# A change to a kernel

A Trainium2 kernel in raw Bass. Each change is traced through the code before it is run; then its result is given, and at the end why.

## The kernel

This version passes the check below. Parts that the changes do not touch are left out, as marked.

~~~python
from contextlib import ExitStack
import concourse.bass as bass
import numpy as np
from concourse import mybir
ALU = mybir.AluOpType
ACT = mybir.ActivationFunctionType
F32 = mybir.dt.float32
F32R = mybir.dt.float32r
BF16 = mybir.dt.bfloat16
I32 = mybir.dt.int32
U16 = mybir.dt.uint16
U32 = mybir.dt.uint32
X = mybir.AxisListType.X
P = 128
D = 256
DC = D // P
TOK = 1024
TILES = TOK // P
BATCHES = 2
BT = TILES // BATCHES
SEQ = BT * P
E = 32
TOP_K = 6
F_EXP = 176
F_SH = 352
CAP = 2 * (TOK * TOP_K // E)
SLOTS = E * CAP
ST = 2
MAIN = ST * P
assert CAP == MAIN + P
MOST_FULL = min(E, (TOK * TOP_K) // (MAIN + 1))
ROW = 296
# ... lines 33 to 35 left out
ROUNDS = (MOST_FULL + 7) // 8
F_HALF = F_EXP // 2
GU = 2 * F_EXP
F_TAIL = P // 2
F_MAIN = F_EXP - F_TAIL
assert F_HALF < F_MAIN <= P and F_TAIL < F_MAIN
RING = 3
OUTS = 4
# ... lines 44 to 51 left out
HD = 128
# ... lines 53 to 56 left out
CH = 4
# ... lines 58 to 80 left out
def program(nc, x_in, w_qkv_a, b_qkv_a, w_out_a, b_out_a, w_qkv_b, w_out_b, q_scale, k_scale, w_router,
            w_shared, w_gate_up, w_down, identity_in, before_in, rope_in, mask_in, slot_rows, expert_out, out):
    with ExitStack() as ctx:
        token_rows = nc.dram_tensor("token_rows", (SLOTS, ROW), F32, kind="Internal").ap()
# ... lines 85 to 91 left out
        x_tok = sb("x_tok", [P, TILES, D])
# ... lines 93 to 96 left out
        halves = sb("halves", [P, 2, DC * WB], F32R)
        raw = sb("raw", [P, 2, DC * GU + 2 * D])
        identity = sb("identity", [P, P])
        before = sb("before", [P, 2, P], BF16)
# ... lines 101 to 118 left out
        pool_turn = sb("pool_turn", [P, 1])
# ... lines 120 to 143 left out
        assert at <= OVER
# ... lines 145 to 150 left out
        qkT, at = part(at, 2 * DC, SEQ)
        v_a, at = part(at, BT, D)
        p_a, at = part(at, 2, SEQ)
        pT_a, at = part(at, BT, SEQ)
        ctxT, at = part(at, DC, SEQ)
        b_out_sb, at = part(at, D)
        at = 9728
        route, at = part(at, 6, TILES, E)
        gated, at = part(at, 2, SEQ)
        hid, at = part(at, 2, SEQ)
        yT, at = part(at, DC, TOK)
        rows_out = yT.rearrange("p c n -> p (c n)").rearrange("p (k m d) -> p k m d", k=OUTS, m=ST)
        odd_sums = yT.rearrange("p c n -> p (c n)").rearrange("p (i d) -> p i d", i=TILES)
        rows_in, at = part(at, 2, ST, ROW)
        third_raw, at = part(at, DC * GU + 2 * D)
        gates, at = part(at, E + 1, ST)
# ... lines 167 to 173 stand in the diff
        zeros = over[:, OVER - ZERO:OVER]
        picked = sb("picked", [P, TILES, E], BF16)
        expert_ids = sb("expert_ids", [P, E])
        fuller = sb("fuller", [P, 2, E])
        full_top = sb("full_top", [P, 8 * ROUNDS])
        full_ids = sb("full_ids", [P, 8 * ROUNDS], I32)
        full_count = sb("full_count", [P, 1], I32)
        top_ids = sb("top_ids", [P, TILES, 8], U32)
        slot_ids = sb("slot_ids", [P, TILES, TOP_K], U32)
        row_ids = sb("row_ids", [P, E + 1, ST], U32)
        unfilled = sb("unfilled", [P, E, ST + 1])
        third_id = sb("third_id", [P, 1], U32)
        slot_of = sb("slot_of", [P, ST + 1])
        bank = [ctx.enter_context(nc.psum_tensor(f"bank{k}", [P, 512], F32)) for k in range(8)]
# ... lines 188 to 193 left out
        wb_loaded = sem("wb_loaded")
# ... lines 195 to 200 left out
        sums_loaded = [sem(f"sums_loaded{b}") for b in range(BATCHES)]
        def phase(prefix, names):
            return {n: sem(f"{prefix}_{n}") for n in names.split()}
# ... lines 204 to 223 left out
        def split(t, n):
            return t.rearrange("p (c n) -> p c n", c=n)
# ... lines 226 to 243 left out
        def normalising(steps, first, ready, place=BT, n=BT):
            tiles = [x_tok[:, bass.ds(first + i, 1), :].rearrange("p o d -> p (o d)") for i in range(n)]
# ... lines 246 to 254 left out
            for i in range(n):
                yield nc.vector.tensor_scalar(xn[:, place + i, 0:D], tiles[i], mean_var[:, i, 0:1],
                                              row_rstd[:, 0, i:i + 1], ALU.subtract, ALU.mult).then_inc(ready, 1)
# ... lines 258 to 285 left out
        (we_hi, we_lo), at = places(2, at, DC * GU)
# ... lines 287 to 300 left out
        def natural(weights):
            by_half = weights[:, 0:DC * GU].rearrange("p (c k n) -> p c k n", c=DC, k=2)
            return by_half[:, :, :, 0:F_MAIN], by_half[:, :, :, F_MAIN:F_EXP]
        def sorted_parts(weights):
            return [t.rearrange("p (c k n) -> p c k n", c=DC, k=2)
                    for t in (weights[:, 0:2 * DC * F_MAIN], weights[:, 2 * DC * F_MAIN:DC * GU])]
        def down_pieces(w, of):
            more = F_MAIN - F_HALF
            return ((w[0:F_HALF, 0:D], of[:, 0:D]), (w[F_HALF:F_MAIN, 0:D], of[0:more, D:2 * D]),
                    (w[0:F_TAIL, D:2 * D], of[more:F_HALF, D:2 * D]))
        def shared_loads(sp, s, first=0, end=SHT):
            for j in range(first, end):
                if j >= 2:
                    sp.wait_ge(s["whi"], j - 1)
                    sp.wait_ge(s["wlo"], j - 1)
                sp.dma_start(raw[:, j % 2, 0:SW], w_shared[j]).then_inc((s["raw0"], s["raw1"])[j % 2], 16)
        rows_of = token_rows.rearrange("(e r) d -> e r d", r=CAP)
        def expert_traffic(sp, layer, sums):
# ... lines 319 to 323 left out
            def gate_up(e):
                if e >= RING:
                    sp.wait_ge(s["ewlo"], e - RING + 1)
                elif e < 2:
                    sp.wait_ge(s["wlo"], e + 2)
                sp.dma_start(weights_in[e % RING][:, 0:DC * GU], w_gate_up[e]).then_inc(gus[e % RING], 16)
            def down(e):
                if e >= RING:
                    sp.wait_ge(s["dn_mm"], e - RING + 1)
# ... lines 333 to 335 left out
                for to, of in down_pieces(w, w_down[e]):
                    sp.dma_start(to, of).then_inc(dns[e % RING], 16)
            def rows(e):
                if e >= 2:
                    sp.wait_ge(s["t_mm"], e - 1)
                    sp.wait_ge(s["taken"], e - 1)
                sp.dma_start(rows_in[:, e % 2].rearrange("p m d -> p (m d)"), row_view[e]).then_inc(ins[e % 2], 16)
            for e in range(2):
                gate_up(e)
                down(e)
            if layer == 0:
                sp.wait_ge(cleared, CLEARED)
            gate_up(2)
            down(2)
            sp.wait_ge(sent, 16 * TILES * TOP_K * (layer + 1))
# ... lines 351 to 353 left out
            sp.dma_start(sums[0][0:TOK, :].rearrange("(i p) d -> p i d", p=P), x_tok[:, :, :]) \
                .then_inc(x_stored, 16)
            for e in range(2, 4):
                rows(e)
                gate_up(e + 1)
            for e in range(4, E + 1):
                if e < E:
                    rows(e)
                if e + 1 < E:
                    gate_up(e + 1)
                if e > 4:
# ... lines 365 to 376 stand in the diff
            sp.dma_start(x_tok[:, 0:BT, :], xv[0]).then_inc(x_loaded, 16)
            sp.dma_start(identity[:, :], identity_in).then_inc(x_loaded, 16)
            sp.dma_start(w_raw_a[:, :, :], w_qkv_a.rearrange("(c p) n -> p c n", p=P)).then_inc(wa_loaded, 16)
            sp.dma_start(b_qkv_sb[:, :], b_qkv_a).then_inc(wa_loaded, 16)
            sp.dma_start(x_tok[:, BT:TILES, :], xv[1]).then_inc(const_loaded, 16)
            sp.dma_start(w_out_a_sb[:, :, :], w_out_a.rearrange("(c p) n -> p c n", p=P)) \
                .then_inc(wo_a_loaded, 16)
            sp.dma_start(b_out_sb, b_out_a.partition_broadcast(P)).then_inc(wo_a_loaded, 16)
            sp.dma_start(before[:, :, :].bitcast(U16), before_in).then_inc(const_loaded, 16)
            sp.dma_start(mask[:, :, :], mask_in).then_inc(const_loaded, 16)
# ... lines 387 to 392 left out
            none = zeros[:, 0:TOK * D // P]
            for _, odd in (sums_0, sums_1):
                sp.dma_start(odd[0:TOK, :].rearrange("(p m) d -> p (m d)", p=P), none).then_inc(cleared, 16)
            sp.dma_start(w_out_b_sb[:, :, :], w_out_b.rearrange("n p d -> p n d")).then_inc(wb_loaded, 16)
            shared_loads(sp, f[0], end=2)
            sp.wait_ge(a["x"], 2 * BATCHES)
# ... lines 399 to 409 left out
            sp.wait_ge(f[1]["routed"], PLACES)
# ... lines 411 to 414 left out
            for b in range(BATCHES):
                sp.wait_ge(x_summed, BATCHES + b + 1)
                sp.dma_start(out[b * SEQ:(b + 1) * SEQ, :].rearrange("(i p) d -> p i d", p=P),
                             x_tok[:, BT * b:BT * (b + 1), :]).then_inc(x_stored, 16)
            sp.wait_ge(x_stored, 16 * (2 + BATCHES))
        def attention_a_pe(pe):
            pe.wait_ge(x_loaded, 32)
            with pe.Fori(0, BATCHES) as b:
                pe.wait_ge(a["xn"], BT * b + BT)
                transpose_batch(a["xnT"])
                pe.wait_ge(a["whi"], 1)
# ... lines 426 to 476 left out
        def count_earlier(pe, s, k):
            first, n = s.groups[k]
            pe.wait_ge(s["routed"], PICKS + PLACES * k)
            for i in range(first, first + n):
                to = s.counts_in[k][:, (i - first) * E:(i - first + 1) * E]
# ... lines 482 to 489 left out
        def logits_by_token(pe, s, k):
            first, n = s.groups[k]
# ... lines 492 to 497 left out
        def turn_pair(pe, s, k):
            first, n = s.groups[k]
            to = bank[k + 1]
# ... lines 501 to 505 left out
        def route_pe(pe, s, first_xn):
            pe.wait_ge(const_loaded, 64)
            pe.wait_ge(a["wlo"], 2)
            for hb in range(BATCHES):
                if hb == 0:
                    pe.wait_ge(first_xn, BT * (BATCHES + 1))
# ... lines 512 to 532 left out
        def ffn_pe(pe, layer):
# ... lines 534 to 536 left out
            def up(j, h):
                u = 2 * j + h
                tok = slice(h * SEQ, (h + 1) * SEQ)
                if h == 0:
                    pe.wait_ge(s["whi"], j + 1)
                    pe.wait_ge(s["wlo"], j + 1)
                if u == 1 and layer == 0:
                    pe.wait_ge(s["routed"], LOGITS + PLACES)
# ... lines 545 to 580 left out
            for u in range(1, 2 * SHT):
                up(u // 2, u % 2)
                if layer and u == 2:
                    pe.wait_ge(s["routed"], LOGITS + 2 * PLACES)
# ... lines 585 to 598 left out
            def turn_rows(e):
                pe.wait_ge((s["in0"], s["in1"])[e % 2], 16 * (e // 2) + 16)
                if e < 2:
                    pe.wait_ge(s["x"], TILES // 2)
                else:
                    pe.wait_ge(s["tlo"], e - 1)
                for c in range(DC):
                    for m in range(ST):
                        last = nc.tensor.transpose(bank[e % 2][:, c * MAIN + m * P:c * MAIN + (m + 1) * P],
                                                   rows_in[:, e % 2, m, c * P:(c + 1) * P], identity[:, :])
                last.then_inc(s["t_mm"], 1)
# ... lines 610 to 615 left out
            def gate_up(e):
                par = e % 2
                pe.wait_ge(s["whi"], e + SHT + 1)
                pe.wait_ge(s["ewlo"], e + 1)
                pe.wait_ge(s["thi"], e + 1)
                pe.wait_ge(s["tlo"], e + 1)
                if e >= 2:
                    pe.wait_ge(s["h"], e - 1)
                hidden_part(bank[2 + par][0:F_MAIN, 0:MAIN], par, 0, MAIN)
                hidden_part(bank[2 + par][:, MAIN:2 * MAIN], par, 2, MAIN).then_inc(s["eg_mm"], 1)
                hidden_part(bank[4 + par][0:F_MAIN, 0:MAIN], par, 1, MAIN).then_inc(s["eu_mm"], 1)
            def down_rows(e):
                par = e % 2
                w = weights_in[e % RING][:, DC * GU:]
                pe.wait_ge((s["dn0"], s["dn1"], s["dn2"])[e % RING], 48 * (e // RING) + 48)
                if e == 0:
                    pe.wait_ge(s["zeroed"], 2)
                pe.wait_ge(s["h"], e + 1)
                if e >= 2:
                    pe.wait_ge(s["copied"], ST * (e - 1))
                for m in range(ST):
                    of = slice(m * D, (m + 1) * D)
                    x = slice(m * P, (m + 1) * P)
                    nc.tensor.matmul(bank[6 + par][:, of], h_sb[0:F_MAIN, par, x], w[0:F_MAIN, 0:D], start=True, stop=False)
                    x = slice(MAIN + m * P, MAIN + (m + 1) * P)
                    last = nc.tensor.matmul(bank[6 + par][:, of], h_sb[0:F_MAIN, par, x], w[0:F_MAIN, D:2 * D],
                                            start=False, stop=True)
# ... lines 643 to 654 stand in the diff
                for c in range(DC):
# ... lines 656 to 680 stand in the diff
            pe.wait_ge(bb["wlo"], 2 * DC)
            pe.wait_ge(wb_loaded, 32)
            def batch_transposes(b):
                pe.wait_ge(bb["xn"], BT * b + BT)
                if b:
                    pe.wait_ge(bb["v"], K_CHUNKS * BT * b)
                transpose_batch(bb["xnT"])
            s = f[1]
            def turn_first():
                pe.wait_ge(bb["xn"], BT * (BATCHES + 1))
# ... lines 691 to 709 left out
            def project(t, c):
                n = CHUNKS * t + c
                if t == TILES - 1:
                    if c < DC:
                        pe.wait_ge(s["turned"], c + 1)
                    elif c == 2:
                        pe.wait_ge(s["routed"], LOGITS)
# ... lines 717 to 733 left out
            def transposed(t, m):
# ... lines 735 to 744 left out
                last.then_inc(bb["t_mm"], 1)
# ... lines 746 to 796 left out
            for t in range(TILES):
                more = t + 1 < TILES
# ... lines 799 to 843 left out
        def attention_a_act(act):
            act.wait_ge(wa_loaded, 32)
            nc.scalar.activation(wa_hi, w_raw_a, ACT.Copy).then_inc(a["whi"], 1)
            act.wait_ge(const_loaded, 64)
            nc.scalar.activation(wr_hi[:, :, :], w_raw_router, ACT.Copy).then_inc(a["whi"], 1)
            with act.Fori(0, BATCHES) as b:
                for c in range(DC):
                    act.wait_ge(a["xnT"], DC * b + c + 1)
                    nc.scalar.activation(xT_hi[:, c, 0:SEQ], bank[c][:, :], ACT.Copy).then_inc(a["xhi"], 1)
# ... lines 853 to 856 left out
                def exponentials(q):
# ... lines 858 to 860 left out
                    nc.scalar.activation(p_a[:, q % 2, :], bank[SCORE_BANKS[q]][:, :], ACT.Exp, bias=nb[:, q, 0:1],
                                         scale=1.0 / 16.0, accum_out=lsum[:, q, 0:1]).then_inc(a["exp"], 1)
                def copy_probs(q):
                    act.wait_ge(a["pt_mm"], BT * b + q + 1)
                    nc.scalar.activation(pT_a[:, :, q * P:(q + 1) * P], split(bank[2 + q % 2][:, :], BT),
                                         ACT.Copy).then_inc(a["pt"], 1)
# ... lines 867 to 875 left out
        def shared_weights_act(act, s, j):
# ... lines 877 to 879 left out
            nc.scalar.activation(wf_hi[:, j % 2, :], raw[:, j % 2, 0:SW], ACT.Copy).then_inc(s["whi"], 1)
        def route_exponentials(act, s, k):
            act.wait_ge(s["routed"], LOGITS + PLACES * k)
            nc.scalar.activation(s.routes[k][:, 1], s.routes[k][:, 0], ACT.Exp).then_inc(routed_exp, 1)
        def round_pair(act, s, k):
            first, n = s.groups[k]
# ... lines 886 to 888 left out
        def ffn_act(act, layer):
            s = f[layer]
            def split_tokens(hb):
# ... lines 892 to 896 left out
                nc.scalar.activation(hid[:, hb, :], bank[6 + hb][:, :], ACT.Copy).then_inc(s["logitT"], 1)
# ... lines 898 to 906 left out
            for u in range(2 * SHT):
# ... lines 908 to 911 left out
                nc.scalar.activation(gated[:, h, :], bank[4 + 3 * h][:, :], ACT.Silu).then_inc(s["silu"], 1)
# ... lines 913 to 917 left out
                nc.scalar.activation(h_hi[:, h, :], hid[:, h, :], ACT.Copy).then_inc(s["hhi"], 1)
# ... lines 919 to 922 left out
            for h in range(2):
                act.wait_ge(s["d_mm"], s.earlier["d_mm"] + 2 * (SHT - 1) + h + 1)
                nc.scalar.activation(yT[:, 0, h * SEQ:(h + 1) * SEQ], bank[2 * h][:, :], ACT.Copy) \
                    .then_inc(s["y0"], 1)
            def split_gate_up(e):
                act.wait_ge((s["gu0"], s["gu1"], s["gu2"])[e % RING], 16 * (e // RING) + 16)
                if e >= 2:
                    act.wait_ge(s["eu_mm"], e - 1)
                for to, of in zip(sorted_parts(we_hi[:, e % 2]), natural(weights_in[e % RING])):
                    last = nc.scalar.activation(to, of, ACT.Copy)
                last.then_inc(s["whi"], 1)
            def split_rows(e):
                act.wait_ge(s["t_mm"], e + 1)
                if e >= 2:
                    act.wait_ge(s["eu_mm"], e - 1)
                nc.scalar.activation(xe_hi[:, e % 2, :], bank[e % 2][:, :], ACT.Copy).then_inc(s["thi"], 1)
            def silu(e):
                act.wait_ge(s["eg_mm"], e + 1)
                if e == 0:
                    act.wait_ge(x_stored, 16 * (layer + 1))
                if e >= 2:
                    act.wait_ge(s["h"], e - 1)
                nc.scalar.activation(gate_sb[:, e % 2, :], bank[2 + e % 2][:, :], ACT.Silu).then_inc(s["gate"], 1)
            def copy_result(e):
                par = e % 2
                act.wait_ge(s["dn_mm"], e + 1)
                act.wait_ge(s["taken"], e + 1)
                if e >= OUTS:
                    act.wait_ge((s["out0"], s["out1"])[par], 16 * ST * ((e - OUTS) // 2 + 1))
# ... lines 952 to 957 stand in the diff
            split_rows(1)
# ... lines 959 to 970 stand in the diff
                for to, of in zip(sorted_parts(we_hi[:, 0]), natural(landed)):
                    last = nc.scalar.activation(to, of, ACT.Copy)
                last.then_inc(s["whi"], 1)
            def more_rows(j):
                act.wait_ge(s["t_mm"], j + (E + 1))
                both = split(xe_hi[:, 0, :], DC)
                nc.scalar.activation(both[:, :, 0:P], split(bank[0][:, :], DC)[:, :, 0:P], ACT.Copy) \
                    .then_inc(s["thi"], 1)
            def more_down(j):
# ... lines 980 to 1008 stand in the diff
        def attention_b_act(act):
            act.wait_ge(wb_loaded, 32)
            w_raw = split(w_raw_b, DC)
            for c in range(DC):
                nc.scalar.activation(halves[:, 0, c * WB:(c + 1) * WB], w_raw[:, c, 0:WB], ACT.Copy) \
                    .then_inc(bb["whi"], 1)
                nc.scalar.activation(wb(0, c, CHUNKS - 1), w_raw[:, c, WB:QKV_B], ACT.Copy).then_inc(bb["whi"], 1)
            KQ = K_CHUNKS + Q_CHUNKS
            def round_rows(b):
                for c in range(DC):
                    act.wait_ge(bb["xnT"], DC * b + c + 1)
                    nc.scalar.activation(xT_hi[:, c, 0:SEQ], bank[c][:, :], ACT.Copy).then_inc(bb["xhi"], 1)
            def square(t, c):
                act.wait_ge(bb["proj"], CHUNKS * t + c + 1)
                src = bank[c % 2][:, :]
                if c < KQ:
# ... lines 1025 to 1027 left out
                    for h in range(CH):
                        of = slice(h * HD, (h + 1) * HD)
# ... lines 1030 to 1032 left out
                else:
                    k = (c - KQ) * CH * HD
                    nc.scalar.activation(v_b[:, t % 3, k:k + CH * HD], src, ACT.Copy).then_inc(bb["v"], 1)
            def copy_transposed(t, m):
                c = T_ORDER[m]
                act.wait_ge(bb["t_mm"], KQ * t + m + 1)
# ... lines 1039 to 1042 left out
                nc.scalar.activation(dst, split(bank[2][:, :], CH), ACT.Copy).then_inc(bb["t"], 1)
            def exponentials(t, g):
# ... lines 1045 to 1049 left out
                for h in range(2):
                    last = nc.scalar.activation(p_b[:, n % 2, h, keys], s_b[:, n % 2, h, keys], ACT.Exp,
                                                bias=nb[:, n % 4, h:h + 1],
                                                scale=rqs[:, t % 2, 2 * g + h:2 * g + h + 1],
                                                accum_out=lsum[:, n % 4, h:h + 1])
                last.then_inc(bb["exp"], 1)
            def copy_probs(t, g):
# ... lines 1057 to 1061 left out
                nc.scalar.activation(pT_b[:, n % 2, k, :], split(bank[3][:, :], 2)[:, k, :],
                                     ACT.Copy).then_inc(bb["pt"], 1)
            def copy_encoded(t, g):
# ... lines 1065 to 1067 left out
                nc.scalar.activation(encT[:, 2 * g:2 * g + 2, :], split(bank[7][:, 0:D], 2),
                                     ACT.Copy).then_inc(bb["e"], 1)
# ... lines 1070 to 1076 left out
            for t in range(TILES):
                more = t + 1 < TILES
                for g in range(NKV):
                    if g == 0 and more and (t + 1) % BT == 0:
                        round_rows((t + 1) // BT)
                    if g == 0 and t == TILES - 2:
                        for c in range(DC):
                            act.wait_ge(s["xnT"], c + 1)
                            nc.scalar.activation(early_xT[:, c, :], bank[c][:, :], ACT.Copy).then_inc(s["turned"], 1)
# ... lines 1086 to 1122 left out
        def attention_a_dve(dve):
            dve.wait_ge(x_loaded, 32)
            normalise(Steps(dve, a["step"]), 0, a["xn"])
            dve.wait_ge(a["whi"], 1)
            nc.vector.tensor_tensor(wa_lo, w_raw_a, wa_hi.bitcast(F32), ALU.subtract).then_inc(a["wlo"], 1)
            dve.wait_ge(const_loaded, 64)
            dve.wait_ge(a["whi"], 2)
            nc.vector.tensor_tensor(wr_lo[:, :, :], w_raw_router, wr_hi[:, :, :].bitcast(F32), ALU.subtract) \
                .then_inc(a["wlo"], 1)
            with dve.Fori(0, BATCHES) as b:
# ... lines 1133 to 1160 left out
                for k in range(2):
                    dve.wait_ge(a["o_mm"], 2 * b + k + 1)
                    xt = x_tok[:, bass.ds(BT * b + 2 * k, 2), :]
                    nc.vector.tensor_tensor(xt, xt, split(bank[6 + k][:, :], 2), ALU.add).then_inc(a["x"], 1)
                assert steps.n == STEPS_A, steps.n
        def add_sums(dve, layer, b):
            dve.wait_ge(sums_loaded[b], 32 * (layer + 1))
            xt = x_tok[:, BT * b:BT * (b + 1), :]
            nc.vector.tensor_tensor(xt, xt, odd_sums[:, BT * b:BT * (b + 1), :], ALU.add).then_inc(x_summed, 1)
        def shared_weights_dve(s, j):
            nc.vector.wait_ge(s["whi"], j + 1)
            nc.vector.tensor_tensor(wf_lo[:, j % 2, :], raw[:, j % 2, 0:SW],
                                    wf_hi[:, j % 2, :].bitcast(F32), ALU.subtract).then_inc(s["wlo"], 1)
        def rest_of_pair(dve, s, k):
            first, n = s.groups[k]
# ... lines 1176 to 1179 left out
        def choosing(dve, s, steps, k):
            first, n = s.groups[k]
            tiles = range(first, first + n)
# ... lines 1183 to 1187 left out
            yield nc.vector.tensor_tensor(r[:, 0], s.logits_in[k], spread(small[:, 0, of], E), ALU.subtract) \
                .then_inc(s["routed"], 1)
# ... lines 1190 to 1212 left out
            yield nc.vector.tensor_tensor(picked[:, of, :], r[:, 3], r[:, 4], ALU.add).then_inc(s["routed"], 1)
# ... lines 1214 to 1223 left out
            yield nc.vector.tensor_tensor(xn[:, place:place + n, D:ID], r[:, 2], spread(small[:, 2, of], E),
                                          ALU.mult).then_inc(s["routed"], 1)
        def placing(dve, s, steps, k):
            first, n = s.groups[k]
# ... lines 1228 to 1234 left out
            yield nc.vector.tensor_tensor(r[:, 5], before_me, r[:, 4], ALU.add).then_inc(s["counted"], 1)
# ... lines 1236 to 1245 left out
            yield nc.vector.scalar_tensor_tensor(slot_ids[:, of, :], slots, -1.0, nowhere, ALU.add, ALU.add) \
                .then_inc(s["routed"], 1)
# ... lines 1248 to 1250 left out
        def ffn_dve(dve, layer, between=None):
# ... lines 1252 to 1276 left out
            if layer == 0:
                split_tokens(0)
                dve.wait_ge(a["x"], 2 * BATCHES)
# ... lines 1280 to 1330 left out
            nc.vector.memset(turn[:, :], 0.0).then_inc(s["routed"], 1)
# ... lines 1332 to 1340 left out
            for k in range(TILES // 2):
                dve.wait_ge(s["yt_mm"], s.earlier["yt_mm"] + k + 1)
                xt = x_tok[:, 2 * k:2 * k + 2, :]
                nc.vector.tensor_tensor(xt, xt, split(bank[4 + k][:, :], 2), ALU.add).then_inc(s["x"], 1)
            def split_rows(e):
                if e >= 2:
                    dve.wait_ge(s["eu_mm"], e - 1)
# ... lines 1348 to 1350 left out
            def take(e):
# ... lines 1352 to 1354 left out
                nc.vector.tensor_tensor(row_ids[:, e, :], rows_in[:, par, :, ID], unfilled[:, e, 0:ST],
                                        ALU.max).then_inc(s["taken"], 1)
            def hidden(e):
                par = e % 2
                dve.wait_ge(s["gate"], e + 1)
                dve.wait_ge(s["eu_mm"], e + 1)
                if e >= 2:
                    dve.wait_ge(s["dn_mm"], e - 1)
                if e == 0:
                    dve.wait_ge(s["zeroed"], 2)
                nc.vector.tensor_tensor(h_sb[0:F_MAIN, par, 0:MAIN], gate_sb[0:F_MAIN, par, 0:MAIN],
                                        bank[4 + par][0:F_MAIN, 0:MAIN], ALU.mult)
                nc.vector.tensor_tensor(h_sb[0:F_TAIL, par, MAIN:2 * MAIN], gate_sb[0:F_TAIL, par, MAIN:2 * MAIN],
                                        bank[2 + par][F_TAIL:P, MAIN:2 * MAIN], ALU.mult).then_inc(s["h"], 1)
            def split_gate_up(e):
                dve.wait_ge(s["whi"], e + SHT + 1)
                if e >= 2:
                    dve.wait_ge(s["eu_mm"], e - 1)
                for to, of, hi in zip(sorted_parts(we_lo[:, e % 2]), natural(weights_in[e % RING]),
                                      sorted_parts(we_hi[:, e % 2])):
                    last = nc.vector.tensor_tensor(to, of, hi.bitcast(F32), ALU.subtract)
                last.then_inc(s["ewlo"], 1)
            split_gate_up(0)
            split_gate_up(1)
            for e in range(2):
                split_rows(e)
                take(e)
            for e in range(E):
                hidden(e)
                if e + 2 < E:
# ... lines 1385 to 1391 stand in the diff
                    last = nc.vector.tensor_tensor(to, of, hi.bitcast(F32), ALU.subtract)
                last.then_inc(s["ewlo"], 1)
            def more_rows(j):
                dve.wait_ge(s["thi"], j + (E + 1))
# ... lines 1396 to 1424 stand in the diff
                add_sums(dve, layer, b)
        def split_weights_b(c):
            w_raw = split(w_raw_b, DC)
            nc.vector.wait_ge(bb["whi"], 2 * c + 2)
            part_hi = halves[:, 0, c * WB:(c + 1) * WB]
            nc.vector.tensor_tensor(halves[:, 1, c * WB:(c + 1) * WB], w_raw[:, c, 0:WB],
                                    part_hi.bitcast(F32), ALU.subtract).then_inc(bb["wlo"], 1)
            nc.vector.tensor_tensor(wb(1, c, CHUNKS - 1), w_raw[:, c, WB:QKV_B],
                                    wb(0, c, CHUNKS - 1).bitcast(F32), ALU.subtract).then_inc(bb["wlo"], 1)
# ... lines 1434 to 1436 left out
        def attention_b_dve(dve):
            s = f[1]
            KQ = K_CHUNKS + Q_CHUNKS
            dve.wait_ge(x_summed, BATCHES)
# ... lines 1441 to 1443 left out
            def rest_of_rows(b):
                for c in range(DC):
                    dve.wait_ge(bb["xhi"], DC * b + c + 1)
                    nc.vector.tensor_tensor(xT_lo[:, c, 0:SEQ], bank[c][:, :], xT_hi[:, c, 0:SEQ].bitcast(F32),
                                            ALU.subtract).then_inc(bb["xlo"], 1)
            def residual(t):
                dve.wait_ge(bb["o_mm"], NKV * (t + 1))
                xt = x_tok[:, t, :]
                nc.vector.tensor_tensor(xt, xt, bank[4][:, 0:D], ALU.add).then_inc(bb["x"], 1)
            def rotate(t, c, newton):
# ... lines 1454 to 1462 left out
                for half in range(2):
                    to = slice(half * HD // 2, (half + 1) * HD // 2)
# ... lines 1465 to 1470 left out
            def maximum(t, g, newton):
                n = NKV * t + g
                first = 0 if t % BT else P
# ... lines 1474 to 1536 left out
            for t in range(TILES):
                more = t + 1 < TILES
# ... lines 1539 to 1546 left out
                if t == TILES - 1:
                    dve.wait_ge(bb["x"], TILES - 2)
                    dve.wait_ge(bb["t_mm"], KQ * TILES)
# ... lines 1550 to 1608 left out
        def make_tables(pool):
            pool.wait_ge(rope_loaded, 16 * 7)
            pool.wait_ge(f[0]["hlo"], 2 * SHT)
            for k in range(4):
                nc.gpsimd.tensor_tensor(tables[:, k], rope_raw[:, k % 2],
                                        scales_raw[:, k, :].unsqueeze(1).to_broadcast([P, BT, HD]), ALU.mult) \
                    .then_inc(bb["tab"], 1)
        def ffn_pool(pool, layer, sums, between=None):
            s = f[layer]
            for g, (first, n) in enumerate(s.groups):
                if first + n == TILES:
                    if layer:
                        pool.wait_ge(bb["x"], TILES)
                    else:
                        pool.wait_ge(s["routed"], 1)
                    nc.gpsimd.memset(third_raw[:, DC * GU + D:], 0.0).then_inc(s["zeroed"], 1)
                pool.wait_ge(s["routed"], PLACES * (g + 1))
                for i in range(first, first + n):
                    for k in range(TOP_K):
                        nc.gpsimd.indirect_dma_start(
                            out=token_rows, out_offset=bass.IndirectOffsetOnAxis(ap=slot_ids[:, i, k:k + 1], axis=0),
                            in_=xn[:, xn_tile(i), :], in_offset=None, bounds_check=SLOTS - 1, oob_is_err=False) \
                            .then_inc(sent, 16)
            if between:
                between(pool)
            def add_rows(e):
                k, par = e // 2, e % 2
                outs = (s["out0"], s["out1"])[par]
                if k:
                    pool.wait_ge(outs, 16 * ST * k)
                for m in range(ST):
                    pool.wait_ge(s["copied"], ST * e + m + 1)
                    nc.gpsimd.indirect_dma_start(
                        out=sums[par], out_offset=bass.IndirectOffsetOnAxis(ap=row_ids[:, e, m:m + 1], axis=0),
# ... lines 1643 to 1696 stand in the diff
        def _(pool):
            nc.gpsimd.iota(expert_ids[:, :], pattern=[[1, E]], base=0, channel_multiplier=0,
                           allow_small_or_imprecise_dtypes=True).then_inc(made, 1)
            nc.gpsimd.memset(zeros, 0.0).then_inc(made, 1)
            nc.gpsimd.memset(raw[:, :, SW:], 0.0).then_inc(made, 1)
            for t, pattern, base, by in (
                    (slot_of[:, 0:ST], [[1, ST]], 0, ST), (slot_of[:, ST:ST + 1], [[1, 1]], MAIN, 1),
                    (xn[:, BT:TILES, ID], [[P, BT]], 0, 1), (xn[:, 0:BT, ID], [[P, BT]], SEQ, 1)):
                nc.gpsimd.iota(t, pattern=pattern, base=base, channel_multiplier=by,
                               allow_small_or_imprecise_dtypes=True)
            nc.gpsimd.memset(xn[:, :, ID + 1:ROW], 0.0).then_inc(made, 1)
            pool.wait_ge(wo_a_loaded, 32)
            with pool.Fori(0, BATCHES) as b:
                pool.wait_ge(a["xn"], BT * b + BT)
                xt = x_tok[:, bass.ds(BT * b, BT), :]
                nc.gpsimd.tensor_tensor(xt, xt, b_out_sb.unsqueeze(1).to_broadcast([P, BT, D]), ALU.add) \
# ... lines 1713 to 1716 left out
            for t in range(TILES):
                for c in range(KQ):
                    n = KQ * t + c
                    pool.wait_ge(bb["rotated"], n + 1)
                    if c >= 4:
                        pool.wait_ge(bb["t_mm"], KQ * t + T_ORDER.index(c - 2) + 1)
                    elif t:
                        last = c if c < K_CHUNKS else c + 2
                        pool.wait_ge(bb["t_mm"], KQ * (t - 1) + T_ORDER.index(last) + 1)
                    nc.gpsimd.tensor_tensor(roped[PLACE[c]], by_twos(rope_a[:, c % 2]), by_twos(rope_b[:, c % 2]),
                                            ALU.add).then_inc(bb["rot"], 1)
                    if c == K_CHUNKS:
                        pool.wait_ge(bb["rk"], t + 1)
                        pool.wait_ge(bb["rot"], n)
                        for k in range(K_CHUNKS):
                            scale = rk[:, t % 2, k * CH:(k + 1) * CH].rearrange("p (i h) -> p i h", i=2)
                            nc.gpsimd.tensor_tensor(roped[k], roped[k],
                                                    scale.unsqueeze(3).to_broadcast([P, 2, CH // 2, HD]),
                                                    ALU.mult).then_inc(bb["krot"], 1)
# ... lines 1736 to 1739 left out
    before = np.stack([np.triu(np.full((P, P), one), 1), np.full((P, P), one)], 1)
# ... lines 1741 to 1748 left out
def kernel(L0_attn_a_hidden_states, L0_attn_a_w_qkv, L0_attn_a_b_qkv, L0_attn_a_w_out, L0_attn_a_b_out,
# ... lines 1750 to 1766 left out
    w_gate_up = np.concatenate([arr(L0_ffn_w_gate), arr(L0_ffn_w_up)], 2)
    w_gate_up = w_gate_up.reshape(E, DC, P, GU).transpose(0, 2, 1, 3).reshape(E, P, DC * GU)
    w_down = arr(L0_ffn_w_down).reshape(E, 2, F_HALF, D).transpose(0, 2, 1, 3).reshape(E, F_HALF, 2 * D)
    identity, before, rope, mask = constants()
# ... lines 1771 to 1799 left out
~~~

## The check

Each version is built for the chip and then run in the instruction-level simulator with its race detector on. The run must end, and the outputs must be finite and agree with the reference within bounds. A version can fail by a data race, a semaphore race, a deadlock, NaN or inf, wrong values, a read of memory that it has not written, or a refusal by the build. The simulator fills memory that was never written with NaN and refuses most reads of bytes that still belong to an earlier tile.

## Change 1, to the kernel above

~~~diff
--- before.py
+++ after.py
@@ -167,7 +167,11 @@
         assert at <= OVER
         gate_h = x_tok[:, :, :].rearrange("p i d -> p (i d)").rearrange("p (k r n) -> p k r n", k=2, r=2)
         gate_sb, h_sb = gate_h[:, 0], gate_h[:, 1]
+        after_routes = route.rearrange("p r i e -> p (r i e)")
+        third_out, third_gate, third_h = (after_routes[:, k * D:(k + 1) * D] for k in range(3))
         weights_in = [raw[:, 1], raw[:, 0], third_raw]
+        landed = third_raw
+        assert (E - 3) % RING == 2 and (E - 2) % RING == 0 and (E - 2) % 2 == 0
         early_xT = raw[:, 0, 0:DC * SEQ].rearrange("p (c n) -> p c n", c=DC)
         early_route = raw[:, 1, 0:6 * BT * E].rearrange("p (r i e) -> p r i e", r=6, i=BT)
         middle_route = raw[:, 0, SW:SW + 6 * 2 * E].rearrange("p (r i e) -> p r i e", r=6, i=2)
@@ -365,12 +369,18 @@
                     down(e - 2)
             down(E - 1)
         def sums_back(sp, layer, sums):
+            s = f[layer]
+            def load(b, t, of):
+                sp.dma_start(t[:, BT * b:BT * (b + 1), :],
+                             of[b * SEQ:(b + 1) * SEQ, :].rearrange("(i p) d -> p i d", p=P)) \
+                    .then_inc(sums_loaded[b], 16)
+            sp.wait_ge(s["out0"], 16 * ST * (E // 2))
+            sp.wait_ge(s["out1"], 16 * ST * (E // 2))
+            for b in range(BATCHES):
+                load(b, odd_sums, sums[1])
             sp.wait_ge(all_added, layer + 1)
             for b in range(BATCHES):
-                tiles = slice(BT * b, BT * (b + 1))
-                for t, of in ((x_tok, sums[0]), (odd_sums, sums[1])):
-                    sp.dma_start(t[:, tiles, :], of[b * SEQ:(b + 1) * SEQ, :].rearrange("(i p) d -> p i d", p=P)) \
-                        .then_inc(sums_loaded[b], 16)
+                load(b, x_tok, sums[0])
         @block.sync
         def _(sp):
             xv = x_in.rearrange("(b i p) d -> b p i d", b=BATCHES, p=P)
@@ -643,12 +653,6 @@
                 last.then_inc(s["dn_mm"], 1)
             turn_rows(0)
             turn_rows(1)
-            for e in range(E):
-                gate_up(e)
-                if e + 2 < E:
-                    turn_rows(e + 2)
-                if e:
-                    down_rows(e - 1)
             def turn_more(j):
                 pe.wait_ge(s["more"], 80 * j + 80)
                 pe.wait_ge(s["tlo"], j + E)
@@ -656,25 +660,35 @@
                     last = nc.tensor.transpose(bank[0][:, c * MAIN:c * MAIN + P],
                                                rows_in[:, 0, 0, c * P:(c + 1) * P], identity[:, :])
                 last.then_inc(s["t_mm"], 1)
-            turn_more(0)
-            down_rows(E - 1)
-            count = pe.value_load(full_count[0:1, 0:1], min_val=1, max_val=MOST_FULL)
-            with pe.Fori(0, count) as j:
+            def gate_up_more(j):
                 pe.wait_ge(s["whi"], j + (E + SHT + 1))
                 pe.wait_ge(s["ewlo"], j + (E + 1))
                 pe.wait_ge(s["tlo"], j + (E + 1))
-                pe.wait_ge(s["h"], j + E)
                 hidden_part(bank[2][0:F_MAIN, 0:P], 0, 0, P)
                 hidden_part(bank[2][:, MAIN:MAIN + P], 0, 2, P).then_inc(s["eg_mm"], 1)
                 hidden_part(bank[4][0:F_MAIN, 0:P], 0, 1, P).then_inc(s["eu_mm"], 1)
-                turn_more(j + 1)
+            def down_more(j):
                 pe.wait_ge(s["dcopy"], j + 1)
                 pe.wait_ge(s["h"], j + (E + 1))
                 pe.wait_ge(s["copied"], j + ST * E)
                 w = weights_in[0][:, DC * GU:]
-                nc.tensor.matmul(bank[6][:, 0:D], h_sb[0:F_MAIN, 0, 0:P], w[0:F_MAIN, 0:D], start=True, stop=False)
-                nc.tensor.matmul(bank[6][:, 0:D], h_sb[0:F_MAIN, 0, MAIN:MAIN + P], w[0:F_MAIN, D:2 * D],
+                nc.tensor.matmul(bank[6][:, 0:D], third_h[0:F_MAIN, 0:P], w[0:F_MAIN, 0:D], start=True, stop=False)
+                nc.tensor.matmul(bank[6][:, 0:D], third_h[0:F_MAIN, P:2 * P], w[0:F_MAIN, D:2 * D],
                                  start=False, stop=True).then_inc(s["dn_mm"], 1)
+            for e in range(E):
+                gate_up(e)
+                if e + 2 < E:
+                    turn_rows(e + 2)
+                if e:
+                    down_rows(e - 1)
+            turn_more(0)
+            down_rows(E - 1)
+            gate_up_more(0)
+            count = pe.value_load(full_count[0:1, 0:1], min_val=1, max_val=MOST_FULL)
+            with pe.Fori(0, count) as j:
+                down_more(j)
+                turn_more(j + 1)
+                gate_up_more(j + 1)
         def attention_b_pe(pe):
             KQ = K_CHUNKS + Q_CHUNKS
             pe.wait_ge(bb["whi"], 2 * DC)
@@ -952,6 +966,15 @@
                 for m in range(ST):
                     nc.scalar.activation(rows_out[:, e % OUTS, m, :], bank[6 + par][:, m * D:(m + 1) * D], ACT.Copy,
                                          scale=gates[:, e, m:m + 1]).then_inc(s["copied"], 1)
+            def third(j):
+                e = act.value_load(full_ids[0:1, bass.ds(j, 1)], min_val=0, max_val=E - 1)
+                act.dma_start(landed[:, 0:DC * GU], w_gate_up[bass.ds(e, 1)].rearrange("o p n -> p (o n)")) \
+                    .then_inc(s["more"], 16)
+                act.dma_start(rows_in[:, 0, 0, :], rows_of[bass.ds(e, 1), MAIN:CAP, :].rearrange("o p d -> p (o d)")) \
+                    .then_inc(s["more"], 16)
+                w = landed[:, DC * GU:]
+                for to, of in down_pieces(w, w_down[bass.ds(e, 1)].rearrange("o p n -> p (o n)")):
+                    act.dma_start(to, of).then_inc(s["more"], 16)
             split_gate_up(0)
             split_gate_up(1)
             split_rows(0)
@@ -959,12 +982,16 @@
             for e in range(E):
                 if e >= 2:
                     copy_result(e - 2)
+                if e == E - 1:
+                    act.wait_ge(s["routed"], s.full)
+                    act.wait_ge(s["ewlo"], E - 2)
+                    act.wait_ge(s["t_mm"], E - 1)
+                    act.wait_ge(s["taken"], E - 1)
+                    third(0)
                 silu(e)
                 if e + 2 < E:
                     split_gate_up(e + 2)
                     split_rows(e + 2)
-            landed = weights_in[(E - 3) % RING]
-            assert (E - 3) % RING == 2 and (E - 2) % RING == 0
             def more_gate_up(j):
                 act.wait_ge(s["more"], 80 * j + 80)
                 act.wait_ge(s["eu_mm"], j + (E - 1))
@@ -980,29 +1007,33 @@
                 act.wait_ge(s["dn_mm"], j + (E - 1))
                 nc.scalar.activation(weights_in[0][0:F_MAIN, DC * GU:], landed[0:F_MAIN, DC * GU:], ACT.Copy) \
                     .then_inc(s["dcopy"], 1)
+            def silu_more(j):
+                act.wait_ge(s["eg_mm"], j + (E + 1))
+                act.wait_ge(s["h"], j + E)
+                nc.scalar.activation(split(third_gate, 2), split(bank[2][:, :], 2)[:, :, 0:P], ACT.Silu) \
+                    .then_inc(s["gate"], 1)
             copy_result(E - 2)
             more_gate_up(0)
             more_rows(0)
             more_down(0)
             copy_result(E - 1)
+            silu_more(0)
             count = act.value_load(full_count[0:1, 0:1], min_val=1, max_val=MOST_FULL)
             with act.Fori(0, count) as j:
-                act.wait_ge(s["eg_mm"], j + (E + 1))
-                nc.scalar.activation(split(gate_sb[:, 0, :], 2)[:, :, 0:P], split(bank[2][:, :], 2)[:, :, 0:P],
-                                     ACT.Silu).then_inc(s["gate"], 1)
-                act.wait_ge(s["more"], 80 * j + 160)
-                act.wait_ge(s["eu_mm"], j + (E + 1))
-                for to, of in zip(sorted_parts(we_hi[:, 0]), natural(landed)):
-                    last = nc.scalar.activation(to, of, ACT.Copy)
-                last.then_inc(s["whi"], 1)
-                more_rows(j + 1)
+                act.wait_ge(s["ewlo"], j + (E + 1))
+                act.wait_ge(s["dcopy"], j + 1)
+                act.wait_ge(s["t_mm"], j + (E + 1))
+                act.wait_ge(s["taken"], j + (E + 1))
+                third(j + 1)
                 act.wait_ge(s["dn_mm"], j + (E + 1))
                 act.wait_ge(s["taken"], j + (E + 1))
-                act.wait_ge(s["out0"], 16 * j + 16 * ST * (E // 2))
-                nc.scalar.activation(rows_out[:, 0, 0, :], bank[6][:, 0:D], ACT.Copy, scale=gates[:, E, 0:1]) \
+                act.wait_ge(s["out0"], 16 * j + 16 * ST * (E // 2 - 1))
+                nc.scalar.activation(third_out, bank[6][:, 0:D], ACT.Copy, scale=gates[:, E, 0:1]) \
                     .then_inc(s["copied"], 1)
-                nc.scalar.activation(weights_in[0][0:F_MAIN, DC * GU:], landed[0:F_MAIN, DC * GU:], ACT.Copy) \
-                    .then_inc(s["dcopy"], 1)
+                more_gate_up(j + 1)
+                more_rows(j + 1)
+                more_down(j + 1)
+                silu_more(j + 1)
             act.wait_ge(s["ewlo"], count + (E + 1))
             act.wait_ge(s["tlo"], count + (E + 1))
             nc.scalar.activation(pause[:, :], expert_ids[:, 0:1], ACT.Copy)
@@ -1385,7 +1416,6 @@
                     split_gate_up(e + 2)
                     split_rows(e + 2)
                     take(e + 2)
-            landed = weights_in[(E - 3) % RING]
             def more_gate_up(j):
                 dve.wait_ge(s["whi"], j + (E + SHT + 1))
                 for to, of, hi in zip(sorted_parts(we_lo[:, 0]), natural(landed), sorted_parts(we_hi[:, 0])):
@@ -1396,29 +1426,33 @@
                 nc.vector.tensor_tensor(split(xe_lo[:, 0, :], DC)[:, :, 0:P], split(bank[0][:, :], DC)[:, :, 0:P],
                                         split(xe_hi[:, 0, :].bitcast(F32), DC)[:, :, 0:P],
                                         ALU.subtract).then_inc(s["tlo"], 1)
-            def take_more(j, first=False):
-                dve.wait_ge(s["more"], 80 * j + 80)
-                if not first:
-                    dve.wait_ge(s["ids"], 3 * j)
+            def take_more(j):
                 e = dve.value_load(full_ids[0:1, bass.ds(j, 1)], min_val=0, max_val=E - 1)
                 nc.vector.tensor_copy(gates[:, E, 0:1], rows_in[:, 0, 0, bass.ds(D + e, 1)])
                 nc.vector.tensor_tensor(third_id[:, :], rows_in[:, 0, 0, ID:ID + 1],
                                         unfilled[:, bass.ds(e, 1), ST], ALU.max).then_inc(s["taken"], 1)
-            dve.wait_ge(s["ewlo"], E)
+            def hidden_more(j):
+                dve.wait_ge(s["gate"], j + (E + 1))
+                dve.wait_ge(s["eu_mm"], j + (E + 1))
+                nc.vector.tensor_tensor(third_h[0:F_MAIN, 0:P], third_gate[0:F_MAIN, 0:P], bank[4][0:F_MAIN, 0:P],
+                                        ALU.mult)
+                nc.vector.tensor_tensor(third_h[0:F_TAIL, P:2 * P], third_gate[0:F_TAIL, P:2 * P],
+                                        bank[2][F_TAIL:P, MAIN:MAIN + P], ALU.mult).then_inc(s["h"], 1)
             more_gate_up(0)
             more_rows(0)
-            take_more(0, first=True)
+            dve.wait_ge(s["more"], 80)
+            take_more(0)
+            hidden_more(0)
             count = dve.value_load(full_count[0:1, 0:1], min_val=1, max_val=MOST_FULL)
             with dve.Fori(0, count) as j:
-                dve.wait_ge(s["gate"], j + (E + 1))
-                dve.wait_ge(s["eu_mm"], j + (E + 1))
-                nc.vector.tensor_tensor(h_sb[0:F_MAIN, 0, 0:P], gate_sb[0:F_MAIN, 0, 0:P], bank[4][0:F_MAIN, 0:P],
-                                        ALU.mult)
-                nc.vector.tensor_tensor(h_sb[0:F_TAIL, 0, MAIN:MAIN + P], gate_sb[0:F_TAIL, 0, MAIN:MAIN + P],
-                                        bank[2][F_TAIL:P, MAIN:MAIN + P], ALU.mult).then_inc(s["h"], 1)
                 more_gate_up(j + 1)
                 more_rows(j + 1)
+                dve.wait_ge(s["more"], 80 * j + 160)
+                dve.wait_ge(s["copied"], j + (ST * E + 1))
+                dve.wait_ge(s["ids"], 2 * j + 1)
                 take_more(j + 1)
+                dve.wait_ge(s["dn_mm"], j + (E + 1))
+                hidden_more(j + 1)
             for c in range(DC if between else 0):
                 between(c)
             for b in range(BATCHES):
@@ -1643,54 +1677,28 @@
                         in_=rows_out[:, e % OUTS, m, :], in_offset=None, bounds_check=TOK - 1, oob_is_err=False,
                         compute_op=ALU.add).then_inc(outs, 16)
             pool.wait_ge(x_stored, 16 * (layer + 1))
+            nc.gpsimd.memset(third_h[:, P:2 * P], 0.0)
             nc.gpsimd.memset(h_sb[:, :, MAIN:2 * MAIN], 0.0).then_inc(s["zeroed"], 1)
-            def load_more(j, first=False):
-                e = pool.value_load(full_ids[0:1, bass.ds(j, 1)], min_val=0, max_val=E - 1)
-                if first:
-                    pool.wait_ge(s["ewlo"], E - 2)
-                    pool.wait_ge(s["dn_mm"], E - 2)
-                    pool.wait_ge(s["t_mm"], E - 1)
-                    pool.wait_ge(s["taken"], E - 1)
-                else:
-                    pool.wait_ge(s["ewlo"], j + E)
-                    pool.wait_ge(s["dcopy"], j)
-                    pool.wait_ge(s["t_mm"], j + E)
-                    pool.wait_ge(s["taken"], j + E)
-                    pool.wait_ge(s["ids"], 3 * j - 2)
-                nc.gpsimd.tensor_tensor(pool_turn[:, :], expert_ids[:, 0:1], expert_ids[:, 0:1], ALU.add) \
-                    .then_inc(s["ids"], 1)
-                landed = weights_in[(E - 3) % RING]
-                pool.dma_start(landed[:, 0:DC * GU],
-                               w_gate_up[bass.ds(e, 1)].rearrange("o p n -> p (o n)")).then_inc(s["more"], 16)
-                w = landed[:, DC * GU:]
-                for to, of in down_pieces(w, w_down[bass.ds(e, 1)].rearrange("o p n -> p (o n)")):
-                    pool.dma_start(to, of).then_inc(s["more"], 16)
-                pool.dma_start(rows_in[:, 0, 0, :], rows_of[bass.ds(e, 1), MAIN:CAP, :]
-                               .rearrange("o p d -> p (o d)")).then_inc(s["more"], 16)
             pool.wait_ge(s["routed"], s.full)
-            for e in range(E - 2):
-                add_rows(e)
-            load_more(0, first=True)
-            for e in range(E - 2, E):
+            for e in range(E):
                 add_rows(e)
             count = pool.value_load(full_count[0:1, 0:1], min_val=1, max_val=MOST_FULL)
             with pool.Fori(0, count) as j:
-                load_more(j + 1)
+                pool.wait_ge(s["taken"], j + (E + 1))
+                nc.gpsimd.tensor_tensor(row_ids[:, E, 0:1], third_id[:, :], expert_ids[:, 0:1].bitcast(U32), ALU.add) \
+                    .then_inc(s["ids"], 1)
+                pool.wait_ge(s["ids"], 2 * j + 1)
                 pool.wait_ge(s["copied"], j + (ST * E + 1))
                 pool.wait_ge(s["out0"], 16 * j + 16 * ST * (E // 2))
-                nc.gpsimd.tensor_tensor(row_ids[:, E, 0:1], third_id[:, :], expert_ids[:, 0:1].bitcast(U32), ALU.add) \
-                    .then_inc(s["ids"], 1)
-                pool.wait_ge(s["ids"], 3 * j + 3)
                 nc.gpsimd.tensor_tensor(pool_turn[:, :], expert_ids[:, 0:1], expert_ids[:, 0:1], ALU.add) \
                     .then_inc(s["ids"], 1)
                 nc.gpsimd.indirect_dma_start(
                     out=sums[0], out_offset=bass.IndirectOffsetOnAxis(ap=row_ids[:, E, 0:1], axis=0),
-                    in_=rows_out[:, 0, 0, :], in_offset=None, bounds_check=TOK - 1, oob_is_err=False,
+                    in_=third_out, in_offset=None, bounds_check=TOK - 1, oob_is_err=False,
                     compute_op=ALU.add).then_inc(s["out0"], 16)
-            pool.wait_ge(s["more"], 80 * count + 80)
             pool.wait_ge(s["out0"], 16 * count + 16 * ST * (E // 2))
             pool.wait_ge(s["out1"], 16 * ST * (E // 2))
-            pool.wait_ge(s["ids"], 3 * count + 1)
+            pool.wait_ge(s["ids"], 2 * count)
             nc.gpsimd.tensor_tensor(pool_turn[:, :], expert_ids[:, 0:1], expert_ids[:, 0:1],
                                     ALU.add).then_inc(all_added, 1)
         @block.gpsimd
~~~

### Trace

1. The hunks, in order.
- Setup: `third_out, third_gate, third_h` are three 256-column views of `route`; `landed = third_raw`.
- `sums_back`: `odd_sums` loads move ahead of `all_added`, behind `out0` and `out1` at 512.
- PE: `gate_up_more(0)` before the loop. Each trip is `down_more(j)`, `turn_more(j+1)`, `gate_up_more(j+1)`; the `h` wait is removed.
- ACT: `third(j)` takes over the five loads on `more`. The loop is reordered, the result goes to `third_out`, and the `out0` threshold becomes `16*j + 480`.
- DVE: `take_more` and `hidden_more` are split, using `ids` at `2*j + 1`.
- Pool: one more memset (`third_h`), `load_more` removed, and `row_ids[:, E, 0:1]` written before the `out0` wait.

2. Space of the new views. `route` holds 6*8*32 = 1536 elements; three views of 256 end at 768. No growth. `third_h` occupies 512:768. The memset covers 640:768 and waits `x_stored`, which follows `sent`, so the routing product from `r[:, 2]` was already consumed by the scatters. Any later use of `route` while the full list is computed would be in left-out lines. The memset is followed on Pool by the `h_sb` memset carrying `zeroed`; each Q7 core executes its share in order, and DVE waited `zeroed` 2 in `hidden(0)`. Partitions 64:112 of the tail half therefore hold zeros for PE.

3. `third(0)` at ACT trip e = 31. `landed` was last expert 29's (29 % 3 = 2). `copy_result(29)` waited `dn_mm` 30, so its down matmul is done. `ewlo` 30 covers the DVE split. Rows of expert 30 sit in `rows_in[:, 0]`: `t_mm` 31 and `taken` 31 close those reads. PE reached `turn_rows(30)` after `gate_up(28)` and DVE `take(30)` after `hidden(28)`, neither needing ACT's `silu(31)`. No cycle. ACT issues plain uncast copies, which the Trainium skill's DMA page allows on HWDGE.

4. `more`. Five DMAs make 80. Waits are 80 and 80j+160, always whole groups. `third(j+1)` waits `ewlo` j+33, `dcopy` j+1, `t_mm` j+33 and `taken` j+33, so all readers of group j have passed before group j+1 is issued. `full_ids` index reaches at most 23; `MOST_FULL` = 6144//257 = 23 and the array holds 24. Closed.

5. Is `gate_up_more` safe without `h`? For 0, `down_rows(31)` waited `h` 32, so banks 2 and 4 were read. For j+1, `down_more(j)` waited `h` j+33. Closed. `turn_more(j+1)` waits `tlo` j+33, freeing bank 0.

6. Can `more_gate_up(j+1)` overwrite `we_hi[:, 0]` early? Its wait `eu_mm` j+32 is one short of `gate_up_more(j)`, at 33+j. But ACT first waits `dn_mm` j+33, which PE increments in `down_more(j)`, after `gate_up_more(j)` in PE order. Closed by `dn_mm`; the same wait protects `weights_in[0]` in `more_down(j+1)`.

7. Hang, trip 0. ACT: `third(1)`, then `dn_mm` 33. PE `down_more(0)`: `dcopy` 1, `h` 33, `copied` 64, all from the prologue. ACT copies (`copied` 65), then splits. PE `turn_more(1)` needs `more` 160 and `tlo` 33. DVE `more_gate_up(1)`, `more_rows(1)`, then `copied` 65 and `ids` 1; Pool gives `ids` 1 after `taken` 33. `hidden_more(1)` needs `gate` 34, from `silu_more(1)` after `gate_up_more(1)`. It moves on. With j = count-1 PE, ACT and DVE run index count; final waits `ewlo` and `tlo` count+33 are reached. Pool's `ids` end at 2*count, its last wait.

8. Early `odd_sums` loads. `rows_out` overlays the same `yT` bytes. `out0` and `out1` at 512 cover 16 experts with two DMAs each, so both the reads of `rows_out` and the adds into `sums[1]` have landed. `third_out` lies outside `yT`. `x_tok` still waits `all_added`. Closed.

9. Is `third_out` free when ACT rewrites it? ACT writes it in each trip after
`act.wait_ge(s["out0"], 16 * j + 16 * ST * (E // 2 - 1))`.
- Trip 0: 480; no previous use of `third_out` in this layer. Fine.
- Trip 1: 496. Pool's trip-0 scatter, which reads `third_out`, carries `out0` from 512 to 528. Finished reading means 528, so 496 is 32 short.
- Trip 2: 512, while the trip-1 scatter raises it to 544.

Does another chain close it? ACT trip 1 waits `taken` 34, thus DVE's `take_more(1)`, thus `ids` 1. Pool increments `ids` to 1 on the `row_ids` add, before its `out0` wait and before it issues the scatter. `copied` 65 is ACT's own. `dn_mm` 34 comes from PE, which waits `dcopy`, `h` and `copied` 65. No chain carries the scatter's completion. The trip-0 read and the trip-1 write of `third_out` are unordered. The old threshold, 16*j + 512, asked for exactly 528 at trip 1.

10. The value 496 also falls between the two DMAs of `add_rows(30)`, both on `out0` from 480. The Trainium skill's DMA page says intermediate counts do not tell which bytes landed when DMAs share a semaphore. Nothing orders ACT trip 1 after 512, so this wait can be met by a mixture, a second reading of the same fault.

11. `row_ids[:, E, 0:1]`. Pool trip 1 waits only `taken` 34 before writing it, while scatter 0 used it as offsets. Its completion, 528, is awaited only afterwards by `pool.wait_ge(s["out0"], 16 * j + ...)`. The old code placed that wait before the write. Whether offsets are consumed at issue the Trainium skill does not say; otherwise this is another overlap. The accumulation into `sums[0]` is ordered, since its wait stays at 512 + 16*j.

12. Reach. Both faults need `count` at least 2. The inputs are left out; mean load is 192 and an expert is full above 256. With `count` 1 only trip 0 runs and steps 3 to 8 close everything.

13. `third_gate`, `third_id` and `gates[:, E]`: `silu_more(j)` waits `h` j+32; `take_more(j+1)` waits `ids` 2j+1 and `copied` j+65. All closed. `hidden_more(j+1)` waits `dn_mm` j+33 before rewriting `third_h`. Closed.

14. Weighing. Nothing fails on trip 0. From trip 1 on, ACT's write of `third_out` is unordered with the previous scatter's read, possible whenever two experts overflow. The offsets write and the ambiguous 496 are secondary. The forecast is a data race on `third_out`, with a pass if the drawn inputs give only one third-tile trip per layer.

Verdict before the run: it fails with a data race (chance of passing: 40 in 100).

### Result

The version failed with a data race.

~~~text
RaceCondition: Single-core race (core 0)
WRITE(halves) without proper synchronization with prior op READ(halves) which is PE instruction #1267, but this WRITE is only synchronized with PE instructions through #1264.
Prior Instruction I-2299 :  PE Matmult out=[dt.float32@bank4_set:[[512, 112], [1, 128]]] in=[dt.float32r@halves_set+3968:[[14336, 128], [1, 128]], dt.float32r@halves_set+2672:[[14336, 128], [1, 112]]] start_tensor_calc=False stop_tensor_calc=False tile_size=(128, 128) tile_position=(0, 0) 
Current Instruction I-6457 : ACT Activation wait:S[wb_loaded]>=32 out=[dt.float32r@halves_set:[[14336, 128], [1, 3584]]] in=[dt.float32@over_set:[[21504, 128], [1, 3584]], 0, 1, 0] func=ActivationFunctionType.Copy  update:S[b_whi]++1
~~~

## Trying a fix

PE instruction #1267, a `bank[4]` matmul 112 rows by 128 columns, matches the `eu_mm` product of `gate_up_more`; it reads `halves`. ACT's 3584-column write is the first of `attention_b_act`. The change ends each trip with `gate_up_more(j + 1)`, so the last trip leaves `gate_up_more(count)`. `silu_more(count)` waits only `eg_mm` count+33, before the `bank[4]` product. The highest `dn_mm` wait, count+32, precedes that whole call, and the final `ewlo` and `tlo` waits cover DVE. ACT must await `eu_mm` count+33, best beside those waits, leaving the overlap inside the loop. Two similar gaps from steps 9 to 11 remain: reuse of `third_out` at trip 1 needs `out0` 528, not 496, and Pool rewrites `row_ids` before awaiting the previous scatter. The ACT threshold must rise and Pool's existing wait must move ahead of its write.

~~~diff
--- before.py
+++ after.py
@@ -1028,5 +1028,5 @@
                 act.wait_ge(s["dn_mm"], j + (E + 1))
                 act.wait_ge(s["taken"], j + (E + 1))
-                act.wait_ge(s["out0"], 16 * j + 16 * ST * (E // 2 - 1))
+                act.wait_ge(s["out0"], 16 * j + 16 * ST * (E // 2))
                 nc.scalar.activation(third_out, bank[6][:, 0:D], ACT.Copy, scale=gates[:, E, 0:1]) \
                     .then_inc(s["copied"], 1)
@@ -1035,4 +1035,5 @@
                 more_down(j + 1)
                 silu_more(j + 1)
+            act.wait_ge(s["eu_mm"], count + (E + 1))
             act.wait_ge(s["ewlo"], count + (E + 1))
             act.wait_ge(s["tlo"], count + (E + 1))
@@ -1686,9 +1687,9 @@
             with pool.Fori(0, count) as j:
                 pool.wait_ge(s["taken"], j + (E + 1))
+                pool.wait_ge(s["out0"], 16 * j + 16 * ST * (E // 2))
                 nc.gpsimd.tensor_tensor(row_ids[:, E, 0:1], third_id[:, :], expert_ids[:, 0:1].bitcast(U32), ALU.add) \
                     .then_inc(s["ids"], 1)
                 pool.wait_ge(s["ids"], 2 * j + 1)
                 pool.wait_ge(s["copied"], j + (ST * E + 1))
-                pool.wait_ge(s["out0"], 16 * j + 16 * ST * (E // 2))
                 nc.gpsimd.tensor_tensor(pool_turn[:, :], expert_ids[:, 0:1], expert_ids[:, 0:1], ALU.add) \
                     .then_inc(s["ids"], 1)
~~~

`eu_mm` reaches 33 in the prologue and count+33 in the last trip, so ACT's wait is reachable and covers every PE read of the split operands before `halves` is reused. At trip j, `out0` 16j+512 needs only earlier scatters, already issued, so neither moved nor raised wait closes a cycle. No space is added. The main risk is another hidden race at a layer boundary whose lines are left out. Chance of passing: 77 in 100.

The patched version passed the check.

The run confirms the three hunks only together; the patched version was not run on a chip. The `eu_mm` wait cures the reported race. `out0` 512 at ACT's trip 0 orders more than `third_out` needs there and gives up overlap with expert 30's adds. "already issued" is false for ACT's wait: at trip 1 Pool may not yet have issued scatter 0, but that scatter waits on no ACT increment later than `copied` 65, which ACT gave in trip 0, so no cycle forms. "waits only `eg_mm` count+33" is not exact either: `silu_more(count)` also waits `h` count+32, which covers nothing of `gate_up_more(count)`.

## Why change 1 failed

A wait on `eg_mm` does not cover the later matmuls of the same `gate_up_more`; the rule follows from where the code attaches each increment, and the message bears it out. Before the change PE's last gate-and-up product raised `eu_mm` to count + 32, and ACT waited `act.wait_ge(s["eu_mm"], j + (E + 1))` each trip.

On a chip this overlap can spoil only the extra round, whose `third_h` no `down_more` consumes, so by the code the output is unharmed (not run).

The trace in hindsight. It reached a data race by another cause, `third_out`. No step asked who reads `halves` after the last trip; step 7 checked the closing waits only for a hang.

Step 12, "With `count` 1 only trip 0 runs and steps 3 to 8 close everything", is false: `gate_up_more(count)` runs for each count, and no ACT wait covered `eu_mm` count + 33. Step 14, "Nothing fails on trip 0", is false likewise, as is its pass for a single trip.

The arithmetic of step 9 recounts correctly: 496 against 528. By the code that second race exists from count 2 on (not run alone); the patched version waits 528 at trip 1. It also moves Pool's `out0` wait ahead of the `row_ids` write of step 11. The results settle neither, and count stays unprinted.

To carry over. When a loop is rotated so that a producer stage runs once more after the last trip, list every buffer that the extra stage reads or writes, and check that the next phase's conflicting access is ordered after the stage's last use of it, by a direct wait or through a chain. An earlier semaphore of the same stage does not give that order.
